# A change to a kernel

A Trainium2 kernel in raw Bass. Each change is traced through the code before it is run; then its result is given, and at the end why.

## The inputs

From the reference program:

~~~python
kernel_name = 'mk_gnn_resnorm_d2_gnn_r8_5178b4'
~~~

The reference program's inputs, by name, type and shape:

~~~text
x: float32 [1250, 768]
src: int32 [21250]
dst: int32 [21250]
L0_gnn_W: float32 [64, 64]
L0_gnn_attn_l: float32 [1, 12, 64]
L0_gnn_attn_r: float32 [1, 12, 64]
L0_gnn_W_res: float32 [64, 64]
L1_gnn_W1: float32 [768, 1024]
L1_gnn_a_src1: float32 [4, 256]
L1_gnn_a_dst1: float32 [4, 256]
L1_gnn_b1: float32 [1024]
L1_gnn_g1: float32 [1024]
L1_gnn_be1: float32 [1024]
L1_gnn_Wr1: float32 [768, 1024]
L1_gnn_br1: float32 [1024]
L1_gnn_W2: float32 [1024, 768]
L1_gnn_a_src2: float32 [1, 768]
L1_gnn_a_dst2: float32 [1, 768]
L1_gnn_b2: float32 [768]
L1_gnn_g2: float32 [768]
L1_gnn_be2: float32 [768]
L1_gnn_Wr2: float32 [1024, 768]
L1_gnn_br2: float32 [768]
~~~

## The kernel

This version passes the check below. Parts that the changes do not touch are left out, as marked.

~~~python
from contextlib import ExitStack
import concourse.bass as bass
from concourse import mybir
F32 = mybir.dt.float32
F32R = mybir.dt.float32r
BF16 = mybir.dt.bfloat16
F16 = mybir.dt.float16
I32 = mybir.dt.int32
U16 = mybir.dt.uint16
ALU = mybir.AluOpType
ACT = mybir.ActivationFunctionType
AX = mybir.AxisListType.X
P = 128
BANK = 512
NO_EDGE_FACTOR = 1.0e29
MAX_FLOOR = -1.0e29
SLOPE = 0.2
LN_EPS = 1e-5
LN_TINY = 2.0 ** -60
class Counter:
    def __init__(self, handle):
        self.handle = handle
        self.value = 0
    def now(self):
        return self, self.value
class Queue:
    def __init__(self):
        self.steps = []
        self.reached = {}
    def after(self, *events):
        for event in events:
            if event is None:
                continue
            counter, value = event
            if self.reached.get(counter, 0) < value:
                self.reached[counter] = value
                self.steps.append(lambda e, c=counter, v=value: e.wait_ge(c.handle, v))
        return self
    def run(self, step, counter=None, by=1):
        if counter is None:
            self.steps.append(step)
            return None
        counter.value += by
        self.steps.append(lambda e: step(e).then_inc(counter.handle, by))
        return counter.now()
    def play(self, engine):
        for step in self.steps:
            step(engine)
def gnn_kernel(nc, x, src, dst, W0, attn_l, attn_r, Wres, W1, a_src1, a_dst1, b1, g1, be1, Wr1, br1,
               W2, a_src2, a_dst2, b2, g2, be2, Wr2, br2, out):
    N, D = x.shape
    E = src.shape[0]
# ... lines 53 to 55 left out
    HC = H1 * C1
    NT = (N + P - 1) // P
    KT = D // P
    KH = HC // P
    EP = 125
    ET = E // EP
    assert EP * ET == E and ET % 2 == 0 and 2 * C0 == P and HC == 2 * BANK
    rows = [min(P, N - i * P) for i in range(NT)]
    pieces = [(c, min(BANK, N - c)) for c in range(0, N, BANK)]
    pair_units = [range(i, i + 2) for i in range(0, NT, 2)]
    units = [range(0, 4), range(4, 7), range(7, 10)]
    RING = 8
    GT = 5
    GROUPS = ET // GT
    WIN = 64
    assert GROUPS * GT == ET and GROUPS % 2 == 0 and NT % 2 == 0 and (NT // 2) * WIN <= BANK
    x1_dram = nc.dram_tensor("x1_spill", (N, D), F32, kind="Internal").ap()
    base_dram = nc.dram_tensor("base_spill", (N, D), F32, kind="Internal").ap()
    with ExitStack() as ctx:
        def sbuf(name, free, dt=F32, parts=P):
            return ctx.enter_context(nc.sbuf_tensor(name, [parts] + list(free), dt))
        def counter(name):
            return Counter(ctx.enter_context(nc.semaphore(name)))
        LC = sbuf("LC", [NT, N])
        LC2 = LC[:, :, :].rearrange("p a b -> p (a b)")
        R1 = sbuf("R1", [10240])
        rowbuf = sbuf("rowbuf", [2, N])
# ... lines 83 to 95 left out
        recip = sbuf("recip", [8])
        psum = ctx.enter_context(nc.psum_tensor("psum", [P, 8, BANK], F32))
        regions = ctx.enter_context(ExitStack())
        R2 = regions.enter_context(nc.sbuf_tensor("R2", [P, 10240], F32))
        R3 = regions.enter_context(nc.sbuf_tensor("R3", [P, 2 * NT * D], F32))
        banks = [psum[:, b, :] for b in range(8)]
        turn_banks, misc_banks, acc_banks = banks[0:2], banks[2:4], banks[4:8]
        def view(region, start, shape, dt=F32, parts=P):
            n = 1
            for s in shape:
                n *= s
            words = n if dt in (F32, F32R, I32) else n // 2
            ap = region[0:parts, start:start + words]
            if dt != F32:
                ap = ap.bitcast(dt)
            if len(shape) == 2:
                ap = ap.rearrange("p (a b) -> p a b", a=shape[0])
            if len(shape) == 3:
                ap = ap.rearrange("p (a b c) -> p a b c", a=shape[0], b=shape[1])
            return ap
        CT = view(R1, 0, [NT, N], U16)
# ... lines 117 to 119 left out
        def edge_view(shape, dt=F32, parts=P):
            ap = view(LC2, edge_at[0], shape, dt, parts)
            n = 1
            for size in shape:
                n *= size
            edge_at[0] += n if dt in (F32, I32) else (n + 1) // 2
            assert edge_at[0] <= NT * N
            return ap
        HOT = GT
# ... lines 129 to 167 left out
        def load(name, dst_ap, src_ap, *waits):
            c = counter("dma_" + name)
            sync.after(*waits)
            return sync.run(lambda e: e.dma_start(dst_ap, src_ap), c, 16)
        def rows_in(name, tile_ap, dram, *waits):
            full = (NT - 1) * P
            a = load(name + "_full", tile_ap[:, 0:NT - 1, :],
                     dram[0:full, :].rearrange("(t p) d -> p t d", p=P), *waits)
            b = load(name + "_last", tile_ap[0:rows[-1], NT - 1, :], dram[full:N, :])
            return a, b
        def spread(vec, parts=P):
            return vec.partition_broadcast(parts)
# ... lines 180 to 193 left out
        ev = pool.run(lambda e: e.memset(zeros, 0.0), c_const)
# ... lines 195 to 205 left out
        c_dve = counter("dve_done")
        c_act = counter("act_done")
        c_pe = counter("pe_done")
# ... lines 209 to 217 left out
        ev = dve.run(lambda e: e.tensor_reduce(group_ends[:, 1:2], groups_f, AX, ALU.max), c_dve)
        dve.after(ev)
        ev = dve.run(lambda e: e.tensor_scalar(group_ends[:, 0:1], group_ends[:, 0:1], float(N - WIN), None, ALU.min),
                     c_dve)
# ... lines 222 to 232 left out
        ev = pe.run(lambda e: e.matmul(banks[4][0:EP, 0:GROUPS], group_ends[:, 0:1].to_broadcast([GROUPS, EP]),
                                       ident[0:GROUPS, 0:GROUPS], start=True, stop=True), c_pe)
        dve.after(ev)
        dve.run(lambda e: e.tensor_copy(base_i[:, 0:GROUPS], banks[2][0:1, 0:GROUPS]), c_dve)
        ev = dve.run(lambda e: e.tensor_reduce(widest, banks[2][0:1, P:P + GROUPS], AX, ALU.max), c_dve)
# ... lines 238 to 241 left out
        ev = dve.run(lambda e: e.tensor_copy(base_all, banks[4][0:EP, 0:GROUPS]), c_dve)
# ... lines 243 to 255 left out
        def load_span(e):
            e.wait_ge(c_dve.handle, ev_span[1])
            span[e.engine] = e.value_load(base_i[0:1, GROUPS:GROUPS + 1], min_val=0, max_val=N)
        def windows_dve(e):
            def window(g, half):
                e.tensor_tensor(hot_win[half], iota_h[0:EP, 0:WIN].unsqueeze(1).to_broadcast([EP, GT, WIN]),
                                dst_rel[:, bass.ds(g * GT, GT)].unsqueeze(2).to_broadcast([EP, GT, WIN]),
                                ALU.is_equal).then_inc(c_win_dst.handle, 1)
            def tile(t, j, again):
                if again:
                    e.wait_ge(c_win_free.handle, t + (1 - HOT))
                e.tensor_scalar(hot_full[j], iota_h[0:EP, :], src_f[:, bass.ds(t, 1)], None,
                                ALU.is_equal).then_inc(c_win_hot.handle, 1)
            def add(g, half):
                e.wait_ge(c_win_sum.handle, g + 1)
                base = e.value_load(base_i[0:1, bass.ds(g, 1)], min_val=0, max_val=N - WIN)
                window = CT[:, :, bass.ds(base, WIN)].rearrange("p (b i) w -> p b i w", b=2)
                e.wait_ge(c_win_added.handle, g)
                e.tensor_tensor(window, window, psum_window(half), ALU.add).then_inc(c_win_added.handle, 1)
            def group(g, half):
                window(g, half)
                for j in range(GT):
                    tile(g * GT + j, j, True)
                    if j == GT // 2:
                        add(g + (-1), 1 - half)
# ... lines 281 to 288 left out
        def psum_window(half):
            return psum[:, 4 * half:4 * half + 2, 0:(NT // 2) * WIN].rearrange("p b (i w) -> p b i w", w=WIN)
        def all_dve(e):
            for g in range(NT // 2):
# ... lines 293 to 305 left out
                e.wait_ge(c_all_hot.handle, (g + 1) * ET)
                e.tensor_scalar(src_f, src_f, float(-2 * P), None, ALU.add).then_inc(c_all_kept.handle, 1)
                e.wait_ge(c_all_kept.handle, 2 * g + 2)
        def dve_counts(e):
            load_span(e)
            with e.If(span[e.engine] < WIN):
                windows_dve(e)
            with e.Else():
                all_dve(e)
        dve.after(ev_rel, ev_CT0)
        dve.steps.append(dve_counts)
        dve.steps.append(lambda e: e.drain().then_inc(c_counted.handle, 1))
        c_counted.value = 1
        ev_counted = c_counted.now()
# ... lines 320 to 340 left out
            def product(buf, g, start, stop):
                last = None
                for a in range(2):
                    k = 2 * g + a
                    for (c, w), bank in zip(pieces, all_sum[a]):
                        if buf is None:
                            last = e.matmul(bank[0:rows[k], 0:w], zeros[:, 0:rows[k]], zeros[:, 0:w],
                                            start=start, stop=stop)
                        else:
                            last = e.matmul(bank[0:rows[k], 0:w], hot_part[buf][:, a * P:a * P + rows[k]],
                                            hot_full[buf][:, c:c + w], start=False, stop=False)
                return last
# ... lines 353 to 361 left out
        def pe_begin(e):
            load_span(e)
            e.sem_inc(c_all_free.handle, 2)
        def pe_segment(e, n):
            with e.If(span[e.engine] < WIN):
                windows_pe(e, 2 * n)
                windows_pe(e, 2 * n + 1)
            if n == GROUPS // 2 - 1:
                with e.Else():
                    all_pe(e)
# ... lines 372 to 374 left out
        def count_segment():
            n = segments[0]
            if n < GROUPS // 2:
                segments[0] += 1
                pe.steps.append(lambda e: pe_segment(e, n))
# ... lines 380 to 383 left out
        def side_bank():
            side[0] ^= 1
            return (3, 7)[side[0]]
# ... lines 387 to 391 left out
        ev = pe.run(lambda e: e.transpose(banks[b_w][:, 2 * P:2 * P + C0], Wres_twice.rearrange("p a b -> p (a b)"),
                                          ident[0:C0, 0:C0]), c_pe)
# ... lines 394 to 406 left out
        ev = pe.run(lambda e: e.matmul(banks[b2_][:, 0:2 * H0], W0_twice.rearrange("p a b -> p (a b)"), attnT,
                                       start=True, stop=True), c_pe)
        act.after(ev)
        for half in range(2):
# ... lines 411 to 454 left out
        def mask_tile(k, ev_ln):
            m = rows[k]
            dve.after(ev_ln)
            dve.run(lambda e: e.scalar_tensor_tensor(
                out=LC[0:m, k, :], in0=LC[0:m, k, :], scalar=NO_EDGE_FACTOR, in1=LC[0:m, k, :], op0=ALU.mult,
                op1=ALU.min), c_dve)
            dve.after(ev_diag)
            return dve.run(lambda e: e.tensor_tensor_reduce(
                colbuf[0:m, 0, 0:m], CT[0:m, k, k * P:k * P + m], ident[0:m, 0:m], 1.0, 0.0, ALU.mult, ALU.add,
                diag_count[0:m, k:k + 1]), c_dve)
        def widen(k):
            m = rows[k]
            b = k % 2
            dve.after(turned_free[b])
            act.after(ev_counted, turned_free[b])
            ev_d = dve.run(lambda e: e.tensor_copy(
                turned[b][:, 0:half_tiles, 0:m], CT[:, 0:half_tiles, k * P:k * P + m]), c_turn_dve)
            for lo, hi, n in ((half_tiles, NT - 1, P), (NT - 1, NT, rows[-1])):
                ev_a = act.run(lambda e, lo=lo, hi=hi, n=n: e.copy(
                    turned[b][0:n, lo:hi, 0:m], CT[0:n, lo:hi, k * P:k * P + m]), c_turn_act)
            return ev_d, ev_a
        wide = widen(0)
        for k in range(NT):
# ... lines 478 to 480 left out
            for i in range(NT):
                ev = pe.run(lambda e, b=b, i=i, m=m: e.transpose(
                    banks[4 * b + i // 4][0:m, (i % 4) * P:(i % 4) * P + rows[i]], turned[b][0:rows[i], i, 0:m],
                    ident[0:rows[i], 0:rows[i]]), c_pe)
            turned_free[b] = ev
            if k + 1 < NT:
# ... lines 487 to 495 left out
        dve.after(ev_diag)
        ring_free = [None] * RING
        ring_at = [0]
        turn_at = [0]
        turn_free = [count_free[0]] * 2
        col_at = [0]
        acc_free = [count_free[1]] * 4
        misc_at = [0]
        misc_free = [count_free[0], count_free[1]]
        def row_of(col, row_ap, piece, free_evs):
            c, w = pieces[piece]
            b = misc_at[0] % 2
            misc_at[0] += 1
            pe.after(misc_free[b], *row_ready)
            for i in range(c // P, (c + w + P - 1) // P):
                m = rows[i]
                ev = pe.run(lambda e, i=i, m=m: e.matmul(
                    misc_banks[b][:, i * P - c:i * P - c + m], att[0:m, i, col:col + 1].to_broadcast([m, P]),
                    ident[0:m, 0:m], start=True, stop=True), c_pe)
            act.after(ev, *free_evs)
            misc_free[b] = act.run(lambda e: e.copy(row_ap[:, c:c + w], misc_banks[b][:, 0:w]), c_act)
            return misc_free[b]
        def edge_maximum(i, row_ap, row_ev, slot, junk):
            m = rows[i]
            dve.after(row_ev, junk_written[0])
            junk_written[0] = dve.run(lambda e: e.tensor_tensor_reduce(
                junk[0:m, :], row_ap[0:m, :], LC[0:m, i, :], 1.0, MAX_FLOOR, ALU.add, ALU.max,
                row_max[0:m, slot:slot + 1]), c_dve)
        def unit_maxima(tiles, slot, dst_col, net):
            n = len(tiles)
            t = row_max[:, slot:slot + net.together * n].rearrange("p (h t) -> p h t", t=n)
            def terms(ap):
                return ap[:, tiles[0]:tiles[-1] + 1, dst_col:dst_col + net.together].rearrange("p t h -> p h t")
            dve.after(junk_written[0])
            ev = dve.run(lambda e: e.tensor_tensor(t, t, terms(att), ALU.add), c_dve)
            dve.after(ev)
            ev = dve.run(lambda e: e.scalar_tensor_tensor(out=t, in0=t, scalar=SLOPE, in1=t, op0=ALU.mult,
                                                          op1=ALU.max), c_dve)
            dve.after(ev)
            return dve.run(lambda e: e.tensor_tensor(t, t, terms(net.att_slope), ALU.subtract), c_dve)
        def relu_row(i, row_ap, row_ev, dst_col, slot, net):
            m = rows[i]
            act.after(row_ev, ring_free[slot])
            return act.run(lambda e: e.activation(ring[0:m, slot, :], row_ap[0:m, :], ACT.Relu,
                                                  bias=net.att_rest[0:m, i, dst_col:dst_col + 1],
                                                  scale=1.0 - SLOPE), c_act)
        def score_row(i, slot, relu_ev, max_slot, max_ev):
            m = rows[i]
            dve.after(relu_ev, max_ev)
            return dve.run(lambda e: e.scalar_tensor_tensor(
                out=ring[0:m, slot, :], in0=ring[0:m, slot, :], scalar=row_max[0:m, max_slot:max_slot + 1],
                in1=LC[0:m, i, :], op0=ALU.subtract, op1=ALU.add), c_dve)
        def columns(s, unit_rows, slots, col_ap, free_evs, bias_of):
            m = rows[s]
            b = turn_at[0] % 2
            turn_at[0] += 1
            pe.after(turn_free[b])
            w = 0
            stretch = {}
            for (slot, ev_s), (h, i) in zip(slots, unit_rows):
                pe.after(ev_s)
                n = rows[i]
                ev = pe.run(lambda e, slot=slot, n=n, w=w: e.transpose(
                    turn_banks[b][0:m, w:w + n], ring[0:n, slot, s * P:s * P + m], ident[0:n, 0:n]), c_pe)
                stretch[h] = stretch.get(h, (w, w))[0], w + n
                w += n
            if s == NT - 1:
                for slot, _ in slots:
                    ring_free[slot] = ev
            act.after(ev, *free_evs)
            for h, (lo, hi) in stretch.items():
                turn_free[b] = act.run(lambda e, h=h, lo=lo, hi=hi: e.activation(
                    col_ap[0:m, lo:hi], turn_banks[b][0:m, lo:hi], ACT.Exp, bias=bias_of(h)), c_act)
            return turn_free[b], stretch
        class Net:
            def __init__(self, together, units, att_slope, att_rest, src_col, dst_col, row_bufs, junk, ring_slots,
                         two_first=False, first_slot=0):
                self.together, self.units = together, units
                self.att_slope, self.att_rest, self.src_col, self.dst_col = att_slope, att_rest, src_col, dst_col
                self.row_bufs, self.junk = row_bufs, junk
                self.ring_slots, self.first_slot = ring_slots, first_slot
                self.two_first = two_first
            def scale_terms(self, *evs):
                dve.after(*evs)
                n = self.att_slope.shape[2]
                dve.run(lambda e: e.tensor_scalar(self.att_slope, att[:, :, 0:n], SLOPE, None, ALU.mult), c_dve)
                return dve.run(lambda e: e.tensor_scalar(self.att_rest, att[:, :, 0:n], 1.0 - SLOPE, None,
                                                         ALU.mult), c_dve)
        junk_written = [None]
        row_ready = []
        max_free = [None, None]
        def attention(net, n_heads, begin_head, column, use, finish, before_columns=lambda: None):
            G, U = net.together, len(net.units)
            todo = [(g, u) for g in range(n_heads // G) for u in range(U)]
            made = {}
            row_evs = {}
            row_readers = {}
            def row_buf(h):
                return net.row_bufs[h % len(net.row_bufs)]
            def make_row(h, piece):
                row_readers.setdefault(h, [])
                row_evs[h] = row_of(net.src_col(h), row_buf(h), piece, row_readers.get(h - len(net.row_bufs), []))
            def beside(old, s):
                g, u = old
                if (g + 1) * G >= n_heads:
                    return
                if u == 0 and (g or not net.two_first):
                    begin_head(g + 1, s)
                k = u - (U - 1 - G)
                if 0 <= k < G and s in (1, 4, 7):
                    make_row((g + 1) * G + k, s // 3)
            def rows_of(unit):
                g, u = unit
                return [(h, i) for h in range(g * G, (g + 1) * G) for i in net.units[u]]
            for n in range(len(todo) + 1):
                new = todo[n] if n < len(todo) else None
                old = todo[n - 1] if n else None
                plan = {}
                if new:
                    g, u = new
                    if not old:
                        for i in range(NT):
                            begin_head(0, i)
                        for h in range(G):
                            for piece in range(len(pieces)):
                                make_row(h, piece)
                    made[new] = []
                    half = 4 * (n % 2)
                    state = {}
                    def maximum(j, h, i, half=half):
                        if j == 0:
                            dve.after(max_free[half // 4])
                        edge_maximum(i, row_buf(h), row_evs[h], half + j, net.junk)
                        row_readers[h].append(junk_written[0])
                    def all_maxima(g=g, u=u, half=half, state=state):
                        state["ev"] = unit_maxima(net.units[u], half, net.dst_col(g * G), net)
                    def relu(j, h, i, state=state):
                        slot = net.first_slot + ring_at[0] % net.ring_slots
                        ring_at[0] += 1
                        state[j] = slot, relu_row(i, row_buf(h), row_evs[h], net.dst_col(h), slot, net)
                        row_readers[h].append(state[j][1])
                    def score(j, i, half=half, state=state, new=new):
                        slot, relu_ev = state[j]
                        made[new].append((slot, score_row(i, slot, relu_ev, half + j, state["ev"])))
                        max_free[half // 4] = made[new][-1][1]
                    new_rows = list(enumerate(rows_of(new)))
                    R = len(new_rows)
                    plan = {}
                    for j, (h, i) in new_rows:
                        plan.setdefault(j, []).append(lambda j=j, h=h, i=i: maximum(j, h, i))
                    plan[R - 1].append(all_maxima)
                    for j, (h, i) in new_rows:
                        plan.setdefault(2 * j - 0.5, []).append(lambda j=j, h=h, i=i: relu(j, h, i))
                        plan.setdefault(R + j, []).append(lambda j=j, i=i: score(j, i))
                if not old:
                    for n_at, at in enumerate(sorted(plan)):
                        for step in plan[at]:
                            step()
                        if net.two_first and n_at < NT:
                            begin_head(1, n_at)
                    before_columns()
                    column(new, 0, rows_of(new), made[new])
                    continue
                for s in range(NT):
                    for at in (s - 0.5, s):
                        for step in plan.get(at, []):
                            step()
                    beside(old, s)
                    if s + 1 < NT:
                        column(old, s + 1, rows_of(old), made[old])
                    elif new and use:
                        column(new, 0, rows_of(new), made[new])
                    if use:
                        use(old, s, net.units[old[1]])
                finish(old, net.units[old[1]])
                if new and not use:
                    column(new, 0, rows_of(new), made[new])
        col_free0 = [()] * COLS0
        col_slot = {}
        agg_free = [None] * 2
        sum_free = [None] * 2
        sum_done = {}
        recip_read = [None]
        c_sum = counter("col_sums")
        for slot in range(RING):
            ring_free[slot] = turned_free[1]
        act.after(ev_LC)
        def unit_number0(unit):
            return unit[0] * len(pair_units) + unit[1]
        def column0(unit, s, unit_rows, slots):
            c = (unit_number0(unit) * NT + s) % COLS0
            col_slot[unit, s] = columns(s, unit_rows, slots, cols0[:, c, :], col_free0[c],
                                        lambda h: att_slope0[0:rows[s], s, h:h + 1])
        def use0(unit, s, tiles):
            g, u = unit
            if s in late0:
                for step in late0.pop(s):
                    step()
            c = (unit_number0(unit) * NT + s) % COLS0
            ev, stretch = col_slot[unit, s]
            b = unit_number0(unit) % 2
            m = rows[s]
            if s == 0:
                pe.after(acc_free[b])
            pe.after(ev)
            for h, (lo, hi) in stretch.items():
                k = (h % 2) * C0
                ev_pe = pe.run(lambda e, h=h, lo=lo, hi=hi, k=k: e.matmul(
                    acc_banks[b][k:k + C0, 0:hi - lo], ft[0:m, s, h, :], cols0[0:m, c, lo:hi],
                    start=(s == 0), stop=(s == NT - 1)), c_pe)
            col_free0[c] = (ev_pe,)
            if s == 0:
                return
            w = hi
            before = (c - 1) % COLS0
            pool.after(ev, sum_free[b] if s == 1 else sum_done[unit])
            first = cols0[:, before, :] if s == 1 else col_sum[:, b, :]
            sum_done[unit] = pool.run(lambda e: e.tensor_tensor(
                col_sum[0:m, b, 0:w], first[0:m, 0:w], cols0[0:m, c, 0:w], ALU.add), c_sum)
            col_free0[c] += (sum_done[unit],)
            if s == 1:
                col_free0[before] += (sum_done[unit],)
        late0 = {}
        def finish0(unit, tiles):
            b = unit_number0(unit) % 2
            w = sum(rows[i] for i in tiles)
            dve.after(c_pe.now(), agg_free[b])
            ev = dve.run(lambda e: e.tensor_copy(aggT[:, b, 0:w], acc_banks[b][:, 0:w]), c_dve)
            acc_free[b] = ev
            late0[3] = [lambda: normalise0(unit, b, tiles, ev)]
            if unit[0] == H0 // 2 - 1:
                for j, i in enumerate(tiles):
                    late0[4 + j] = [lambda i=i: first_sum(i)]
                    late0[6 + 2 * j] = [lambda i=i: first_norm(i)]
            if unit == (H0 // 2 - 1, len(pair_units) - 2):
                load_first_weights()
        def normalise0(unit, b, tiles, ev):
            g, u = unit
            ob = acc_banks[2 + b]
            pe.after(ev, sum_done[unit], acc_free[2 + b])
            w = sum(rows[i] for i in tiles)
            at = 0
            sums_at = 2 * P
            for j, i in enumerate(tiles):
                n = rows[i]
                agg_free[b] = pe.run(lambda e, j=j, n=n, at=at: e.transpose(
                    ob[0:n, j * P:(j + 1) * P], aggT[:, b, at:at + n], ident[:, :]), c_pe)
                for k in range(2):
                    ev = pe.run(lambda e, j=j, n=n, at=at, k=k: e.matmul(
                        ob[0:n, sums_at + 2 * j + k:sums_at + 2 * j + k + 1], col_sum[:, b, k * w + at:k * w + at + n],
                        ones_col[:, :], start=True, stop=True), c_pe)
                at += n
            sum_free[b] = ev
            dve.after(ev, recip_read[0])
            last = rows[tiles[-1]]
            groups = [(0, 4, P)] if last == P else [(0, 2, P), (2, 4, last)]
            for lo, hi, m in groups:
                ev = dve.run(lambda e, lo=lo, hi=hi, m=m: e.tensor_scalar(
                    recip[0:m, lo:hi], ob[0:m, sums_at + lo:sums_at + hi], 1e-16, None, ALU.max), c_dve)
            dve.after(ev)
            for lo, hi, m in groups:
                ev = dve.run(lambda e, lo=lo, hi=hi, m=m: e.reciprocal(recip[0:m, lo:hi], recip[0:m, lo:hi]), c_dve)
            dve.after(ev)
            for j, i in enumerate(tiles):
                for k in range(2):
                    n = rows[i]
                    dst_ap = acc0[0:n, i, (2 * g + k) * C0:(2 * g + k + 1) * C0]
                    ev = dve.run(lambda e, j=j, k=k, n=n, dst_ap=dst_ap: e.scalar_tensor_tensor(
                        out=dst_ap, in0=ob[0:n, j * P + k * C0:j * P + (k + 1) * C0],
                        scalar=recip[0:n, 2 * j + k:2 * j + k + 1], in1=dst_ap, op0=ALU.mult, op1=ALU.add), c_dve)
            acc_free[2 + b] = recip_read[0] = ev
            acc0_done[0] = ev
        c_pool_rstd = counter("rstd")
        ev_x0, x0_read, ev_x1, ev_spill = {}, {}, [], []
        stats_read = [None, None]
        def norm_stats(i, ap, width, waits=()):
            m = rows[i]
            half = width // 2
            b = i % 2
            dve.after(*waits, stats_read[b])
            dve.run(lambda e: e.bn_stats(stats[0:m, b, 0:6], ap[:, 0:half]))
            ev = dve.run(lambda e: e.bn_stats(stats[0:m, b, 6:12], ap[:, half:width]), c_dve)
            dve.after(ev)
            ev = stats_read[b] = dve.run(lambda e: e.bn_aggr(moments[0:m, i, :], stats[0:m, b, :]), c_dve)
            dve.after(ev)
            ev = dve.run(lambda e: e.tensor_scalar(rstd[0:m, i:i + 1], moments[0:m, i, 1:2], LN_EPS, None, ALU.add),
                         c_dve)
            pool.after(ev)
            return pool.run(lambda e: e.tensor_tensor(rstd[0:m, i:i + 1], rstd[0:m, i:i + 1], minus_half[0:m, :],
                                                      ALU.pow), c_pool_rstd)
        norm_ready = {}
        acc0_done = [None]
        def load_x0(i):
            if i < NT:
                ev_x0[i] = load(f"x0_{i}", x0[0:rows[i], i % X0, :], x[i * P:i * P + rows[i], :], x0_read.get(i - X0),
                                ev_rhs)
        def first_sum(i):
            m = rows[i]
            tile = acc0[0:m, i, :]
            dve.after(acc0_done[0], ev_x0[i])
            ev = x0_read[i] = dve.run(lambda e: e.scalar_tensor_tensor(
                out=tile, in0=tile, scalar=0.0, in1=x0[0:m, i % X0, :], op0=ALU.max, op1=ALU.add), c_dve)
            load_x0(i + X0)
            norm_ready[i] = norm_stats(i, tile, D, [ev])
        def first_norm(i):
            m = rows[i]
            tile = acc0[0:m, i, :]
            dve.after(norm_ready[i])
            ev_x1.append(dve.run(lambda e: e.tensor_scalar(
                tile, tile, moments[0:m, i, 0:1], rstd[0:m, i:i + 1], ALU.subtract, ALU.mult), c_dve))
            ev_spill.append(load(f"x1_out_{i}", x1_dram[i * P:i * P + m, :], tile, ev_x1[-1]))
# ... lines 807 to 809 left out
        def load_first_weights():
            free = [ring_free[s] for s in range(2)]
            w1_ev[0] = [load("w1_0", W1_first, W1[:, 0:C1].rearrange("(k p) c -> p k c", p=P), *free),
                        load("a1s_0", a1_first[0], spread(a_src1[0])),
                        load("a1d_0", a1_first[1], spread(a_dst1[0]))]
        def begin0(g, i):
            pass
        net0 = Net(2, pair_units, att_slope0, view(R1, RING * N, [NT, 2 * H0]), lambda h: h, lambda h: H0 + h,
# ... lines 818 to 829 left out
        ev = act.run(lambda e: e.activation(diag_ln[:, 0:NT - 1], diag_count[:, 0:NT - 1], ACT.Ln, bias=2.0, scale=2.0), c_act)
        ev = act.run(lambda e: e.activation(diag_ln[0:rows[-1], NT - 1:NT], diag_count[0:rows[-1], NT - 1:NT],
                                            ACT.Ln, bias=2.0, scale=2.0), c_act)
# ... lines 833 to 858 left out
        XL = NT * (C1 + 1)
# ... lines 860 to 879 left out
        def begin1(h, i):
# ... lines 881 to 916 left out
            row_ready[:] = [ev]
        def column1(unit, s, unit_rows, slots):
            c = col_at[0] % 3
            col_at[0] += 1
            ev, _ = columns(s, unit_rows, slots, colbuf[:, c, :], [col_free[c]],
                            lambda h: net1.att_slope[0:rows[s], s, 2 * h:2 * h + 1])
            col_slot[unit, s] = c, ev
        def use1(unit, s, tiles):
            h, u = unit
            c, ev = col_slot[unit, s]
# ... lines 927 to 937 left out
            if s == NT - 1:
                xl_free[h] = col_free[c]
        def finish1(unit, tiles):
            h, u = unit
            if u == 0:
# ... lines 943 to 965 left out
        ring_at[0] = (RING - 1 - last_slots - (H1 * NT - last_slots)) % (RING - 1)
# ... lines 967 to 974 left out
        def load_residual_weights():
            free = [ring_free[s] for s in range(RING - 1 - last_slots)] + [junk_written[0]]
            for k in range(KT - 1):
                ev_wr1.append(load(f"wr1_{k}", Wr1_k[k], Wr1[k * P:(k + 1) * P, :], *free))
            ev_wr1.append(load(f"wr1_{KT - 1}", Wr1_k[KT - 1], Wr1[(KT - 1) * P:KT * P, :], w1_free[0], vec_free[0]))
            ev_v.extend([load("br1", br1_row, spread(br1)),
                         load("g1", vecs1[:, 0, :], spread(g1), xl_free[H1 - 2]),
                         load("be1", vecs1[:, 1, :], spread(be1))])
            pool.after(xl_free[H1 - 2])
            ev_or.append(pool.run(lambda e: e.memset(ones_row, 1.0), counter("ones_row")))
# ... lines 985 to 1031 left out
        junk2_at = 2 * NT * D - (N // 2 + 1 + 2 * NT)
        junk2 = view(R3, junk2_at, [N], BF16)
        att_slope2 = view(R3, junk2_at + N // 2 + 1, [NT, 2])
        assert tail + 5 * D <= junk2_at
        br2_row = rowbuf[:, 0, 0:D]
        ones2 = rowbuf[:, 0, D:D + P]
        XL2 = D + 2
        xl2 = view(R2, 0, [NT, XL2])
        vec2_at = NT * (XL2)
        RING2 = 4
        first_slot = RING - 2
        wr2_at = [(KH - W2_EARLY) * D + k * D for k in range(2)] + [k * D for k in range(KH - W2_EARLY)]
        wr2_at += [w2_at[0] + k * D for k in range(2)]
        Wr2_k = [view(R3, tail + 4 * D, [D])] + [view(R1, at, [D]) for at in wr2_at]
        WR2_EARLY = 3
        assert wr2_at[1] + D <= w2_at[0] and wr2_at[-1] + D <= first_slot * N and len(Wr2_k) == KH
        ev_w2 += [load(f"w2_{k}", W2_k[k], W2[k * P:(k + 1) * P, :], ev_wr1_done) for k in range(W2_EARLY, KH)]
        ev_a2 = [load("a2s", a2_b[0], spread(a_src2[0]), ev_h1[-1], ev_wr1_done),
# ... lines 1050 to 1056 left out
        ev_ones2 = pool.run(lambda e: e.memset(xl2[:, :, D:XL2], 1.0), counter("xl2_ones"))
        halves = [(0, BANK), (BANK, D - BANK)]
        ev_att2 = None
        for i in range(NT):
            m = rows[i]
            pair = (i % 2) * 2
            pe.after(*ev_w2, ev_h1T, acc_free[pair], acc_free[pair + 1])
            for half, (c, w) in enumerate(halves):
                for k in range(KH):
                    ev = pe.run(lambda e, k=k, m=m, i=i, c=c, w=w, b=pair + half: e.matmul(
                        acc_banks[b][0:m, 0:w], h1T[:, k, i * P:i * P + m], W2_k[k][:, c:c + w],
                        start=(k == 0), stop=(k == KH - 1)), c_pe)
            act.after(ev, ev_ones2)
            for half, (c, w) in enumerate(halves):
                ev = act.run(lambda e, m=m, i=i, c=c, w=w, b=pair + half: e.copy(
                    xl2[0:m, i, c:c + w], acc_banks[b][0:m, 0:w]), c_act)
            acc_free[pair] = acc_free[pair + 1] = ev
            dve.after(ev, *ev_a2)
            for s in range(2):
                dve.after(ev_att2)
                ev_att2 = dve.run(lambda e, i=i, m=m, s=s: e.tensor_tensor_reduce(
                    rowbuf[0:m, 1, 0:D], xl2[0:m, i, 0:D], a2_b[s][0:m, :], 1.0, 0.0, ALU.mult, ALU.add,
                    att[0:m, i, s:s + 1]), c_dve)
        ev_w2_done = c_pe.now()
        be2_row = view(R2, vec2_at + 2 * D, [D])
        dve.after(*ev_a2, load("be2", be2_row, spread(be2), ev_h1T))
        ev_br2 = dve.run(lambda e: e.tensor_tensor(br2_row, br2_row, be2_row, ALU.add), c_dve)
        ev_wr2 += [load(f"wr2_{k}", Wr2_k[k], Wr2[k * P:(k + 1) * P, :], ev_w2_done) for k in range(WR2_EARLY, KH)]
        ev_base = []
        x1_back_free = [None, None]
        def base_stage():
            for i in range(NT):
                m = rows[i]
                pair = (i % 2) * 2
                s = i % 2
                ev_xb = load(f"x1b_{i}", x1_back[s][0:m, :], x1_dram[i * P:i * P + m, :], *ev_spill, x1_back_free[s],
                             ev_h1[-1])
                pe.after(*ev_wr2, ev_br2, ev_or2, acc_free[pair], acc_free[pair + 1])
                for half, (c, w) in enumerate(halves):
                    for k in range(KH):
                        pe.run(lambda e, k=k, m=m, i=i, c=c, w=w, b=pair + half: e.matmul(
                            acc_banks[b][0:m, 0:w], h1T[:, k, i * P:i * P + m], Wr2_k[k][:, c:c + w],
                            start=(k == 0), stop=False))
                    ev = pe.run(lambda e, m=m, c=c, w=w, b=pair + half: e.matmul(
                        acc_banks[b][0:m, 0:w], ones2[0:1, 0:m], br2_row[0:1, c:c + w], start=False, stop=True), c_pe)
                dve.after(ev, ev_xb)
                for half, (c, w) in enumerate(halves):
                    ev = dve.run(lambda e, m=m, s=s, c=c, w=w, b=pair + half: e.tensor_tensor(
                        x1_back[s][0:m, c:c + w], acc_banks[b][0:m, 0:w], x1_back[s][0:m, c:c + w], ALU.add), c_dve)
                acc_free[pair] = acc_free[pair + 1] = ev
                x1_back_free[s] = load(f"base_{i}", base_dram[i * P:i * P + m, :], x1_back[s][0:m, :], ev)
                ev_base.append(x1_back_free[s])
            ev_wr2_done = c_pe.now()
            act.after(ev_wr2_done)
            for b in range(RING - RING2, first_slot):
                ring_free[b] = ev_wr2_done
            for i in range(NT):
                m = rows[i]
                ev = act.run(lambda e, m=m, i=i: e.copy(xl2_hi[0:m, i, :], xl2[0:m, i, :]), c_act)
                dve.after(ev)
                xl2_split.append(dve.run(lambda e, m=m, i=i: e.tensor_tensor(
                    xl2_lo[0:m, i, :], xl2[0:m, i, :], xl2_hi[0:m, i, :].bitcast(F32), ALU.subtract), c_dve))
            for i in range(BASE_TILES):
                load_base(i, ev_wr2_done)
        W2N = len(pair_units[0]) * P
        regions.close()
        xl2_lo = sbuf("xl2_lo", [NT, XL2], F32R)
        sbuf("r2_rest", [10240 - NT * XL2])
        xl2_hi = sbuf("xl2_hi", [NT, XL2], F32R)
        xl2_split = []
        cols_at = NT * XL2
        cols_hi = sbuf("cols_hi", [NT + 1, W2N], F32R)
        cols_lo = sbuf("cols_lo", [NT + 1, W2N], F32R)
        assert cols_at + 2 * (NT + 1) * W2N <= junk2_at
        exp2 = rowbuf[:, 0, 0:2 * W2N].rearrange("p (a b) -> p a b", a=2)
        exp2_free = [None, None]
        BASE_TILES = (RING - RING2) * N // D
        base_sb = view(R1, 0, [BASE_TILES, D])
        ev_bl, base_read = {}, {}
        def load_base(i, *waits):
            if i < NT:
                ev_bl[i] = load(f"base_in_{i}", base_sb[0:rows[i], i % BASE_TILES, :],
                                base_dram[i * P:i * P + rows[i], :], ev_base[i], base_read.get(i - BASE_TILES), *waits)
        vecs2 = view(R2, vec2_at, [2, D])
        assert vec2_at + 3 * D <= 10240
        ev_v2 = [load(f"vec2_{n}", vecs2[:, n, :], spread(v), ev_h1T) for n, v in enumerate((b2, g2))]
        for b in range(first_slot, RING):
            ring_free[b] = ev_w2_done
        ring_at[0] = RING2 - 2
        y_bufs = [view_ap for view_ap in (colbuf[:, :, :].rearrange("p a b -> p (a b)")[:, 0:D],
                                          colbuf[:, :, :].rearrange("p a b -> p (a b)")[:, D:2 * D])]
        cols2_free = {}
        col2_at = [0]
        y_free = [col_free[2], col_free[2]]
        c_out = []
        def column2(unit, s, unit_rows, slots):
            c = col2_at[0] % (NT + 1)
            col2_at[0] += 1
            m = rows[s]
            b = s % 2
            free = [cols2_free[c]] if c in cols2_free else ev_base
            ev, stretch = columns(s, unit_rows, slots, exp2[:, b, :], [exp2_free[b], *free],
                                  lambda h: att_slope2[0:m, s, 0:1])
            w = stretch[0][1]
            act.after(ev)
            ev_hi = act.run(lambda e: e.copy(cols_hi[0:m, c, 0:w], exp2[0:m, b, 0:w]), c_act)
            pool.after(ev_hi, *free)
            ev_lo = exp2_free[b] = pool.run(lambda e: e.tensor_tensor(
                cols_lo[0:m, c, 0:w], exp2[0:m, b, 0:w], cols_hi[0:m, c, 0:w].bitcast(F32), ALU.subtract), c_lo)
            col_ready[unit, s] = c, ev_hi, ev_lo
        c_lo = counter("exp_rest")
        col_ready = {}
        halves2 = [(0, BANK), (BANK, XL2 - BANK)]
        def finish2(unit, tiles):
            at = 0
            ready = []
            for j, i in enumerate(tiles):
                n = rows[i]
                pair = 2 * j
                pe.after(acc_free[pair], acc_free[pair + 1])
                for s in range(NT):
                    m = rows[s]
                    place, *evs = col_ready[unit, s]
                    pe.after(*evs, xl2_split[s])
                    for step, (col, xs) in enumerate(((cols_hi, xl2_hi), (cols_hi, xl2_lo), (cols_lo, xl2_hi))):
                        for half, (c, w) in enumerate(halves2):
                            ev = pe.run(lambda e, s=s, m=m, n=n, at=at, c=c, w=w, b=pair + half, place=place,
                                        col=col, xs=xs, step=step: e.matmul(
                                            acc_banks[b][0:n, 0:w], col[0:m, place, at:at + n],
                                            xs[0:m, s, c:c + w], start=(s == 0 and step == 0),
                                            stop=(s == NT - 1 and step == 2)), c_pe)
                    cols2_free[place] = ev
                at += n
                y = y_bufs[j][0:n, :]
                dve.after(ev, y_free[j], *ev_v2)
                r = recip[0:n, j:j + 1]
                ev = dve.run(lambda e, n=n, r=r, b=pair + 1: e.tensor_scalar(
                    r, acc_banks[b][0:n, D - BANK:D - BANK + 1], 1e-16, None, ALU.add), c_dve)
                dve.after(ev)
                ev = dve.run(lambda e, r=r: e.reciprocal(r, r), c_dve)
                dve.after(ev)
                for half, (c, w) in enumerate(halves):
                    ev = dve.run(lambda e, n=n, r=r, y=y, c=c, w=w, b=pair + half: e.scalar_tensor_tensor(
                        out=y[:, c:c + w], in0=acc_banks[b][0:n, 0:w], scalar=r, in1=vecs2[0:n, 0, c:c + w],
                        op0=ALU.mult, op1=ALU.add), c_dve)
                acc_free[pair] = acc_free[pair + 1] = ev
                ready.append((i, n, y, norm_stats(i, y, D, [ev])))
            evs = []
            for i, n, y, ev in ready:
                dve.after(ev)
                evs.append(dve.run(lambda e, n=n, i=i, y=y: e.scalar_tensor_tensor(
                    out=y, in0=y, scalar=moments[0:n, i, 0:1], in1=vecs2[0:n, 1, :], op0=ALU.subtract,
                    op1=ALU.mult), c_dve))
            for k, (i, n, y, _) in enumerate(ready):
                dve.after(evs[k], ev_bl[i])
                evs[k] = base_read[i] = dve.run(lambda e, n=n, i=i, y=y: e.scalar_tensor_tensor(
                    out=y, in0=y, scalar=rstd[0:n, i:i + 1], in1=base_sb[0:n, i % BASE_TILES, :], op0=ALU.mult,
                    op1=ALU.add), c_dve)
                load_base(i + BASE_TILES)
            for k, (i, n, y, _) in enumerate(ready):
                evs[k] = norm_stats(i, y, D, [evs[k]])
            for k, (i, n, y, _) in enumerate(ready):
                dve.after(evs[k])
                ev = dve.run(lambda e, n=n, i=i, y=y: e.tensor_scalar(
                    y, y, moments[0:n, i, 0:1], rstd[0:n, i:i + 1], ALU.subtract, ALU.mult), c_dve)
                y_free[k] = load(f"out_{i}", out[i * P:i * P + n, :], y, ev)
                c_out.append(y_free[k])
        net2 = Net(1, pair_units, att_slope2, view(R1, RING * N, [NT, 2]), lambda h: 0, lambda h: 1,
                   [rowbuf[:, 1, :]], junk2, RING2, first_slot=RING - RING2)
        act.after(net2.scale_terms(ev_att2))
        row_ready[:] = [ev_att2]
        attention(net2, 1, begin0, column2, None, finish2, base_stage)
        sync.after(*c_out)
        block = ctx.enter_context(nc.Block())
        @block.sync
        def _(e):
            sync.play(e)
        @block.tensor
        def _(e):
            pe.play(e)
        @block.scalar
        def _(e):
            act.play(e)
        @block.vector
        def _(e):
            dve.play(e)
        @block.gpsimd
        def _(e):
            pool.play(e)
_INS = ['x', 'src', 'dst', 'L0_gnn_W', 'L0_gnn_attn_l', 'L0_gnn_attn_r', 'L0_gnn_W_res', 'L1_gnn_W1',
        'L1_gnn_a_src1', 'L1_gnn_a_dst1', 'L1_gnn_b1', 'L1_gnn_g1', 'L1_gnn_be1', 'L1_gnn_Wr1', 'L1_gnn_br1',
        'L1_gnn_W2', 'L1_gnn_a_src2', 'L1_gnn_a_dst2', 'L1_gnn_b2', 'L1_gnn_g2', 'L1_gnn_be2', 'L1_gnn_Wr2',
        'L1_gnn_br2']
def kernel(**inputs):
    import numpy as _np
    import concourse.bacc as _bacc
    from concourse import mybir as _mybir
    from concourse.bass_utils import run_bass_kernel_spmd as _run
    nc = _bacc.Bacc("TRN2", target_bir_lowering=False, num_devices=1)
    arrays, args = {}, []
    for name in _INS:
        a = _np.ascontiguousarray(inputs[name])
        arrays[f"in_{name}_dram"] = a
        args.append(nc.dram_tensor(f"in_{name}_dram", a.shape, _mybir.dt.from_np(a.dtype), kind="ExternalInput").ap())
    out = nc.dram_tensor("out_dram", inputs['x'].shape, _mybir.dt.float32, kind="ExternalOutput").ap()
    gnn_kernel(nc, *args, out)
    r = _run(nc, [arrays], core_ids=[0])
    return r.results[0]["out_dram"]
~~~

## The check

Each version is built for the chip and then run in the instruction-level simulator with its race detector on. The run must end, and the outputs must be finite and agree with the reference within bounds. A version can fail by a data race, a semaphore race, a deadlock, NaN or inf, wrong values, a read of memory that it has not written, or a refusal by the build. The simulator fills memory that was never written with NaN and refuses most reads of bytes that still belong to an earlier tile.

## Change 1, to the kernel above

~~~diff
--- before.py
+++ after.py
@@ -584,7 +584,7 @@
         junk_written = [None]
         row_ready = []
         max_free = [None, None]
-        def attention(net, n_heads, begin_head, column, use, finish, before_columns=lambda: None):
+        def attention(net, n_heads, begin_head, column, use, finish):
             G, U = net.together, len(net.units)
             todo = [(g, u) for g in range(n_heads // G) for u in range(U)]
             made = {}
@@ -653,7 +653,6 @@
                             step()
                         if net.two_first and n_at < NT:
                             begin_head(1, n_at)
-                    before_columns()
                     column(new, 0, rows_of(new), made[new])
                     continue
                 for s in range(NT):
@@ -663,13 +662,10 @@
                     beside(old, s)
                     if s + 1 < NT:
                         column(old, s + 1, rows_of(old), made[old])
-                    elif new and use:
+                    elif new:
                         column(new, 0, rows_of(new), made[new])
-                    if use:
-                        use(old, s, net.units[old[1]])
+                    use(old, s, net.units[old[1]])
                 finish(old, net.units[old[1]])
-                if new and not use:
-                    column(new, 0, rows_of(new), made[new])
         col_free0 = [()] * COLS0
         col_slot = {}
         agg_free = [None] * 2
@@ -1149,7 +1145,24 @@
         col2_at = [0]
         y_free = [col_free[2], col_free[2]]
         c_out = []
-        def column2(unit, s, unit_rows, slots):
+        def rows2(u):
+            tiles = pair_units[u]
+            half = 4 * (u % 2)
+            dve.after(max_free[half // 4])
+            for j, i in enumerate(tiles):
+                edge_maximum(i, rowbuf[:, 1, :], row2[-1], half + j, junk2)
+            ev_max = unit_maxima(tiles, half, 1, net2)
+            made2[u] = []
+            relus = []
+            for j, i in enumerate(tiles):
+                slot = RING - RING2 + ring_at[0] % RING2
+                ring_at[0] += 1
+                relus.append((i, slot, relu_row(i, rowbuf[:, 1, :], row2[-1], 1, slot, net2)))
+            for j, (i, slot, ev) in enumerate(relus):
+                made2[u].append((slot, score_row(i, slot, ev, half + j, ev_max)))
+            max_free[half // 4] = made2[u][-1][1]
+        def column2(u, s):
+            unit_rows, slots = [(0, i) for i in pair_units[u]], made2[u]
             c = col2_at[0] % (NT + 1)
             col2_at[0] += 1
             m = rows[s]
@@ -1163,44 +1176,43 @@
             pool.after(ev_hi, *free)
             ev_lo = exp2_free[b] = pool.run(lambda e: e.tensor_tensor(
                 cols_lo[0:m, c, 0:w], exp2[0:m, b, 0:w], cols_hi[0:m, c, 0:w].bitcast(F32), ALU.subtract), c_lo)
-            col_ready[unit, s] = c, ev_hi, ev_lo
+            col_ready[u, s] = c, ev_hi, ev_lo
         c_lo = counter("exp_rest")
         col_ready = {}
         halves2 = [(0, BANK), (BANK, XL2 - BANK)]
-        def finish2(unit, tiles):
-            at = 0
-            ready = []
-            for j, i in enumerate(tiles):
-                n = rows[i]
-                pair = 2 * j
+        def product2(u, s, j, at):
+            n, m = rows[pair_units[u][j]], rows[s]
+            pair = 2 * j
+            place, *evs = col_ready[u, s]
+            pe.after(*evs, xl2_split[s])
+            if s == 0:
                 pe.after(acc_free[pair], acc_free[pair + 1])
-                for s in range(NT):
-                    m = rows[s]
-                    place, *evs = col_ready[unit, s]
-                    pe.after(*evs, xl2_split[s])
-                    for step, (col, xs) in enumerate(((cols_hi, xl2_hi), (cols_hi, xl2_lo), (cols_lo, xl2_hi))):
-                        for half, (c, w) in enumerate(halves2):
-                            ev = pe.run(lambda e, s=s, m=m, n=n, at=at, c=c, w=w, b=pair + half, place=place,
-                                        col=col, xs=xs, step=step: e.matmul(
-                                            acc_banks[b][0:n, 0:w], col[0:m, place, at:at + n],
-                                            xs[0:m, s, c:c + w], start=(s == 0 and step == 0),
-                                            stop=(s == NT - 1 and step == 2)), c_pe)
-                    cols2_free[place] = ev
-                at += n
-                y = y_bufs[j][0:n, :]
-                dve.after(ev, y_free[j], *ev_v2)
-                r = recip[0:n, j:j + 1]
-                ev = dve.run(lambda e, n=n, r=r, b=pair + 1: e.tensor_scalar(
-                    r, acc_banks[b][0:n, D - BANK:D - BANK + 1], 1e-16, None, ALU.add), c_dve)
-                dve.after(ev)
-                ev = dve.run(lambda e, r=r: e.reciprocal(r, r), c_dve)
-                dve.after(ev)
-                for half, (c, w) in enumerate(halves):
-                    ev = dve.run(lambda e, n=n, r=r, y=y, c=c, w=w, b=pair + half: e.scalar_tensor_tensor(
-                        out=y[:, c:c + w], in0=acc_banks[b][0:n, 0:w], scalar=r, in1=vecs2[0:n, 0, c:c + w],
-                        op0=ALU.mult, op1=ALU.add), c_dve)
-                acc_free[pair] = acc_free[pair + 1] = ev
-                ready.append((i, n, y, norm_stats(i, y, D, [ev])))
+            for step, (col, xs) in enumerate(((cols_hi, xl2_hi), (cols_hi, xl2_lo), (cols_lo, xl2_hi))):
+                for half, (c, w) in enumerate(halves2):
+                    ev = pe.run(lambda e, c=c, w=w, b=pair + half, col=col, xs=xs, step=step: e.matmul(
+                        acc_banks[b][0:n, 0:w], col[0:m, place, at:at + n], xs[0:m, s, c:c + w],
+                        start=(s == 0 and step == 0), stop=(s == NT - 1 and step == 2)), c_pe)
+            cols2_free[place] = ev
+            return ev
+        def divide2(u, j, ev):
+            i = pair_units[u][j]
+            n = rows[i]
+            pair = 2 * j
+            y = y_bufs[j][0:n, :]
+            dve.after(ev, y_free[j], *ev_v2)
+            r = recip[0:n, j:j + 1]
+            ev = dve.run(lambda e: e.tensor_scalar(
+                r, acc_banks[pair + 1][0:n, D - BANK:D - BANK + 1], 1e-16, None, ALU.add), c_dve)
+            dve.after(ev)
+            ev = dve.run(lambda e: e.reciprocal(r, r), c_dve)
+            dve.after(ev)
+            for half, (c, w) in enumerate(halves):
+                ev = dve.run(lambda e, c=c, w=w, b=pair + half: e.scalar_tensor_tensor(
+                    out=y[:, c:c + w], in0=acc_banks[b][0:n, 0:w], scalar=r, in1=vecs2[0:n, 0, c:c + w],
+                    op0=ALU.mult, op1=ALU.add), c_dve)
+            acc_free[pair] = acc_free[pair + 1] = ev
+            return i, n, y, norm_stats(i, y, D, [ev])
+        def finish2(ready):
             evs = []
             for i, n, y, ev in ready:
                 dve.after(ev)
@@ -1221,11 +1233,28 @@
                     y, y, moments[0:n, i, 0:1], rstd[0:n, i:i + 1], ALU.subtract, ALU.mult), c_dve)
                 y_free[k] = load(f"out_{i}", out[i * P:i * P + n, :], y, ev)
                 c_out.append(y_free[k])
-        net2 = Net(1, pair_units, att_slope2, view(R1, RING * N, [NT, 2]), lambda h: 0, lambda h: 1,
-                   [rowbuf[:, 1, :]], junk2, RING2, first_slot=RING - RING2)
+        net2 = Net(1, pair_units, att_slope2, view(R1, RING * N, [NT, 2]), None, None, None, junk2, RING2)
         act.after(net2.scale_terms(ev_att2))
         row_ready[:] = [ev_att2]
-        attention(net2, 1, begin0, column2, None, finish2, base_stage)
+        made2, units_n = {}, len(pair_units)
+        row2 = [row_of(0, rowbuf[:, 1, :], piece, []) for piece in range(len(pieces))]
+        rows2(0)
+        base_stage()
+        rows2(1)
+        for s in range(NT):
+            column2(0, s)
+        for u in range(units_n):
+            for s in range(NT):
+                ev = product2(u, s, 0, 0)
+            ready = [divide2(u, 0, ev)]
+            for s in range(NT):
+                ev = product2(u, s, 1, rows[pair_units[u][0]])
+                if u + 1 < units_n:
+                    column2(u + 1, s)
+            ready.append(divide2(u, 1, ev))
+            if u + 2 < units_n:
+                rows2(u + 2)
+            finish2(ready)
         sync.after(*c_out)
         block = ctx.enter_context(nc.Block())
         @block.sync
~~~

### Trace

1. Hunks in order.
 - `attention` loses the parameter `before_columns`, its call, and the `use is None` branches.
 - `column2(u, s)` takes its rows from `pair_units[u]` and `made2[u]`. New `rows2(u)` makes the maxima, relus and scores of one pair, touching `row_max`, `junk2`, ring slots 4 to 7, `max_free` and `ring_at`.
 - `finish2` is split into `product2` (one source tile s, one destination j, `acc_banks[2j]` and `[2j+1]`), `divide2`, and a tail `finish2(ready)`.
 - `net2` is built with None for unused fields, and the `attention(net2, ...)` call becomes an explicit schedule that puts `column2(u + 1, s)` between the j = 1 products.

2. Other callers of `attention`. The layer 0 and 1 calls stand in lines left out, so whether one passes `before_columns` or a None `use` is not visible. `use0` and `use1` exist and both nets need them. For a given `use`, the new branch gives the same steps in the same order as the old one. The printed lines show no fault.

3. Names and arguments. `row_of(0, rowbuf[:, 1, :], piece, [])` matches the old `make_row`, whose `row_readers.get(-1, [])` was empty. `relu_row(i, row, row2[-1], 1, slot, net2)` matches the signature `(i, row_ap, row_ev, dst_col, slot, net)`. `unit_maxima(tiles, half, 1, net2)` reads `net.together` = 1 and `net.att_slope`, both set. `net2.src_col`, `row_bufs` and `first_slot` are no longer read. `made2`, `row2` and `units_n` are bound before `rows2(0)` runs. `made2[u]` for unit u+1 is filled by `rows2(1)` before the loop, or by `rows2(u + 2)` one trip earlier. Each name has its definition first.

4. Do late-bound lambdas pick up wrong values? In `product2`, n, m, s, at and place are locals of one call; the loop variables c, b, col, xs and step are defaults. In `divide2`, r, y, n and pair are per call, and c, w and b are defaults. In `product2` w is a default too: `lambda e, c=c, w=w, ...`. Nothing is shared between calls.

5. Ring slots. With NT = 10 there are five pairs. `ring_at[0] = RING2 - 2` = 2, so `rows2(0)` takes 4 + 2 and 4 + 3, slots 6 and 7, freed by `ev_w2_done`. `rows2(1)` has `ring_at` 4 and takes slots 4 and 5. Slot 4 lies over late Wr2 data; `base_stage` sets `ring_free[b] = ev_wr2_done` for 4 and 5, and `rows2(1)` is emitted after `base_stage()`. `rows2(2)` returns to 6 and 7: `column2(0, 9)` has already set `ring_free[slot] = ev` at `s == NT - 1`, and `act.after(row_ev, ring_free[slot])` waits on it. `rows2(3)` reuses 4 and 5 in trip u = 1, after `column2(1, 9)` of trip u = 0. `rows2(4)` in trip u = 2 follows `column2(2, 9)` of trip u = 1. Reuse is always behind the last transpose.

6. Row maxima. `half` alternates 0, 4, 0, 4, 0. `dve.after(max_free[half // 4])` waits for the last score of the unit two back, and that value is set at the end of each `rows2`. `edge_maximum` waits for `row2[-1]`, the last ACT copy; since `c_act` counts one engine's ordered increments, it covers all pieces. `rowbuf[:, 1, :]` was scratch for `ev_att2`, and `row_of` still has PE wait on `*row_ready` before the copies. `junk2` is chained by `junk_written`, and `assert cols_at + 2 * (NT + 1) * W2N <= junk2_at` keeps it clear of the columns.

7. Are the NT + 1 = 11 column places overwritten too early, now that two units overlap? Unit 0 takes places 0 to 9. In trip u = 0, all j = 0 products come first and set `cols2_free[place]`, which would be too early an event if used. Then:
 - s = 0: `product2(0, 0, 1)` overwrites `cols2_free[0]`; `column2(1, 0)` takes place 10, not in the dictionary, so `free` is `ev_base`.
 - s = 1: `product2(0, 1, 1)`; `column2(1, 1)` takes place 0, whose event is the j = 1 product of s = 0.
 - s = 9: place 8, freed by `product2(0, 8, 1)`.
 Trip u = 1: unit 2 starts at 20 % 11 = 9, last used by (0, 9) with its j = 1 event; s = 1 takes place 10, holding (1, 0), whose j = 1 product was just emitted; s = 9 takes place 29 % 11 = 7, holding (1, 8), also finished. The lag of one place holds in later trips since each adds ten. ACT waits on `*free` inside `columns`, Pool in `pool.after(ev_hi, *free)`. No stale event is used.

8. First write of `cols_hi` and `exp2` over old R3 and `rowbuf` data. Both wait on `ev_base`, a list filled by `base_stage()`, which precedes `column2(0, 0)`. The two `exp2` halves go by s % 2 with `exp2_free[b]` set to the Pool subtract, itself behind `ev_hi`; all ten columns of unit 0 at once still rotate through that wait.

9. PSUM. j = 0 accumulates in `acc_banks[0:2]`, banks 4 and 5; j = 1 in banks 6 and 7. Each has `start` once at s = 0, step 0 and `stop` at s = 9, step 2. Transposes for `column2(u + 1, s)` fall inside the open j = 1 group but write banks 0 and 1. The Trainium skill says that a first_mm clears only the bank and quadrants its output is in, so the open sums survive. DVE reads banks 4 and 5 in `divide2(u, 0)` while PE writes 6 and 7: different banks. PE re-enters banks 4 and 5 in `product2(u + 1, 0, 0)`, which does `pe.after(acc_free[pair], acc_free[pair + 1])` on the event set by `divide2(u, 0)`; the same for j = 1. In trip 0 `acc_free` comes from the DVE adds of `base_stage`. The waits on `evs` and `xl2_split[s]` are kept for each product, j = 1 included.

10. Last trip, u = 4: tiles 8 and 9, `at` = 128, n = `rows[9]`, no `column2` and no `rows2`. `stretch[0][1]` is at most W2N = 256. The sum column stays `D - BANK` of bank pair + 1, as `halves2` lays it out.

11. y buffers. `divide2(u, j)` waits on `y_free[j]`; `finish2` of the previous trip set it to the output DMA. `finish2(ready)` indexes k as j, and `ready` is appended in that order. `stats` uses i % 2, with `stats_read` waited on; i = 2u + j keeps the halves apart. `recip` column j is rewritten only after the norm of the same j was waited for. `load_base` and `base_read` are untouched.

12. Could the new order deadlock? Pool now holds the rstd power of `divide2(u, 0)` ahead of the `cols_lo` subtracts of unit u+1, and ACT's exp waits on those subtracts. The power waits on DVE, DVE on the j = 0 products, and those on columns from the prior trip. `divide2` also waits on output DMAs of the prior trip, whose queue entries follow work already emitted. Every `after` names an event recorded earlier in the emission, so following waits backwards always ends. For ACT and DVE around `base_stage`, relus of unit 1 come behind the xl2 copies, which wait only on PE base products. No cycle closes.

13. Weighing. Semaphores remain one engine per counter or one per DMA; no size grows; no new operand type appears. The riskiest new access is the write of `cols_hi` and `cols_lo` for unit u+1 while unit u is being multiplied, closed by `cols2_free[place] = ev` in the j = 1 product that last read the place, emitted before the `column2` that reuses it. The residue of doubt is the hidden `attention` calls. The forecast is that this version will pass.

Verdict before the run: it passes the check (chance of passing: 91 in 100).

### Result

The version passed the check.

## Why change 1 passed

A near version failed with a data race:

~~~text
PsumBankConflict: PSUM bank conflict (core 0): PE WRITE(psum) and the earlier DVE READ(psum) both use PSUM bank 6, partitions 0-31, and nothing orders them: the earlier instruction is DVE instruction #1715 and engine PE is only synchronized with DVE instructions through #1712.
[cut]
~~~

From that version to this one:

~~~diff
--- before.py
+++ after.py
@@ -1186,4 +1186,6 @@
             place, *evs = col_ready[u, s]
             pe.after(*evs, xl2_split[s])
+            if s == 0:
+                pe.after(acc_free[pair], acc_free[pair + 1])
             for step, (col, xs) in enumerate(((cols_hi, xl2_hi), (cols_hi, xl2_lo), (cols_lo, xl2_hi))):
                 for half, (c, w) in enumerate(halves2):
~~~

The easiest break is PE re-entering a destination's banks while DVE still drains the previous pair. The line that prevents it is `if s == 0:` / `pe.after(acc_free[pair], acc_free[pair + 1])` in `product2`; the old `finish2` held the same wait. `divide2` sets `acc_free[pair]` after its last read.

The near version lacks only these lines. Bank 6 is `acc_banks[2]`, half 0 of j = 1. The likely pair, which the message does not name, is the half 0 `scalar_tensor_tensor` of `divide2(0, 1)` against the first matmul of `product2(1, 0, 1)`. The ids fit: counting from the `rstd` `tensor_scalar` of `divide2(0, 0)`, a DVE `tensor_scalar`, a `reciprocal` and that read follow, three instructions on, as #1715 is from #1712.

Banks 4 and 5 escaped by accident. The Pool power of `divide2(0, 0)` stands ahead of unit 1's `cols_lo` subtracts, whose events PE awaits. `divide2(0, 1)` comes after every `column2(1, s)`, so no event that PE awaits before the first matmul of `product2(1, 0, 1)` covers it. At u = 0, `xl2_split[0]` already orders PE behind the base adds.

The rule comes from the message, and the Trainium skill agrees: engines sharing a bank and quadrant need a semaphore between them.

On a chip. No chip run of this version is shown, and a pass in the simulator leaves that open.

The trace in hindsight. The forecast was right. Step 9 decided it: it quotes `pe.after(acc_free[pair], acc_free[pair + 1])` at the start of each accumulation and ties it to `divide2` for both j. Recounted: slots 6 and 7 then 4 and 5, places 20 % 11 = 9 and 29 % 11 = 7, the ids of unit 1 in places 10 and 0 to 8. Step 13 named column reuse as the riskiest access; the near run shows bank 6 to be at least as exposed. Step 2 rested on left-out `attention` calls, a doubt that the pass settles for the build and the simulator.

To carry over. When one accumulation loop is split into per-step calls and interleaved with other work, check that the first matmul into each PSUM bank still waits for that bank's last read, for every destination, since another queue's order may cover one bank and not the next.
